# A change to a kernel

A Trainium2 kernel in raw Bass. Each change is traced through the code before it is run; then its result is given, and at the end why.

## The inputs

From the reference program:

~~~python
kernel_name = 'mk_prb_d1_jaxref_r8_989fe9'
_drawn_inputs = setup_inputs
def setup_inputs(seed: int=0):
    np.random.seed(seed)
    _w = jnp.asarray
    def _L0_attn_setup():
        import jax, jax.numpy as jnp
        import numpy as np
        H = 16
        TOPK_RATIO = 0.05
        LN_EPS = 1e-05
        def _layernorm(t, gamma, beta):
            mu = t.mean(-1, keepdims=True)
            var = t.var(-1, keepdims=True)
            return (t - mu) * jax.lax.rsqrt(var + LN_EPS) * gamma + beta
        key = jax.random.key(seed)
        ks = jax.random.split(key, 4)
        B, N, C = (2, 256, 128)
        x = jax.random.normal(ks[0], (B, N, C), dtype=jnp.float32)
        Wqkv = jax.random.normal(ks[1], (3 * C, C), dtype=jnp.float32) * (1.0 / np.sqrt(C))
        Wproj = jax.random.normal(ks[2], (C, C), dtype=jnp.float32) * (1.0 / np.sqrt(C))
        return {'x': x, 'Wqkv': Wqkv, 'bqkv': jnp.zeros((3 * C,), jnp.float32), 'q_gamma': jnp.ones((C // H,), jnp.float32), 'q_beta': jnp.zeros((C // H,), jnp.float32), 'k_gamma': jnp.ones((C // H,), jnp.float32), 'k_beta': jnp.zeros((C // H,), jnp.float32), 'alpha': jnp.full((H,), 0.5, jnp.float32), 'Wproj': Wproj, 'bproj': jnp.zeros((C,), jnp.float32)}
    _L0_attn_in = _L0_attn_setup()
    def _L0_ffn_setup():
        import jax, jax.numpy as jnp
        import numpy as np
        NUM_OPS, B, T, D = (8, 8, 64, 128)
        key = jax.random.key(seed)
        k1, k2, k3, k4 = jax.random.split(key, 4)
        x = jax.random.normal(k1, (B, T, D), dtype=jnp.float32)
        W = jax.random.normal(k2, (NUM_OPS, D, D), dtype=jnp.float32) * 0.02
        b = jnp.zeros((NUM_OPS, D), dtype=jnp.float32)
        logits = 0.001 * jax.random.normal(k3, (NUM_OPS,), dtype=jnp.float32)
        u = jax.random.uniform(k4, (NUM_OPS,), dtype=jnp.float32, minval=1e-06, maxval=1.0 - 1e-06)
        return {'x': x, 'W': W, 'b': b, 'logits': logits, 'u': u}
    _L0_ffn_in = _L0_ffn_setup()
    _d = {'L0_attn_x': _L0_attn_in['x'], 'L0_attn_Wqkv': _L0_attn_in['Wqkv'], 'L0_attn_bqkv': _L0_attn_in['bqkv'], 'L0_attn_q_gamma': _L0_attn_in['q_gamma'], 'L0_attn_q_beta': _L0_attn_in['q_beta'], 'L0_attn_k_gamma': _L0_attn_in['k_gamma'], 'L0_attn_k_beta': _L0_attn_in['k_beta'], 'L0_attn_alpha': _L0_attn_in['alpha'], 'L0_attn_Wproj': _L0_attn_in['Wproj'], 'L0_attn_bproj': _L0_attn_in['bproj'], 'L0_ffn_W': _L0_ffn_in['W'], 'L0_ffn_b': _L0_ffn_in['b'], 'L0_ffn_logits': _L0_ffn_in['logits'], 'L0_ffn_u': _L0_ffn_in['u']}
    _x0 = _d['L0_attn_x']
    _d['L0_attn_x'] = jax.random.normal(jax.random.fold_in(jax.random.key(seed), 1), (32, 256, 128), dtype=_x0.dtype)
    del _x0
    return _d
def setup_inputs(seed=0):
    import zlib
    import numpy as np
    out = dict(_drawn_inputs(seed))
    spreads = {'L0_attn_bqkv': (0.0, 0.1),
     'L0_attn_q_gamma': (1.0, 0.2),
     'L0_attn_q_beta': (0.0, 0.1),
     'L0_attn_k_gamma': (1.0, 0.2),
     'L0_attn_k_beta': (0.0, 0.8),
     'L0_attn_alpha': (0.5, 0.6),
     'L0_attn_bproj': (0.0, 0.1),
     'L0_ffn_b': (0.0, 0.1)}
    factors = {}
    for name, (base, spread) in spreads.items():
        noise = np.random.default_rng([zlib.crc32(name.encode()), seed]).standard_normal(out[name].shape)
        drawn = base * np.exp(spread * noise) if base else spread * noise
        out[name] = jnp.asarray(drawn.astype(out[name].dtype))
    for name, factor in factors.items():
        out[name] = (out[name] * factor).astype(out[name].dtype)
    return out
~~~

## The kernel

This version passes the check below. Parts that the changes do not touch are left out, as marked.

~~~python
from contextlib import ExitStack
import numpy as np
import concourse.bass as bass
from concourse import mybir
F32 = mybir.dt.float32
BF16 = mybir.dt.bfloat16
ALU = mybir.AluOpType
ACT = mybir.ActivationFunctionType
AX_X = mybir.AxisListType.X
P = 128
H = 16
D = 8
C = H * D
N = 256
NT = N // P
TOPK = max(1, int(N * 0.05))
LN_EPS = 1e-5
SUM_EPS = 1e-8
Z_EPS = 1e-6
SCORE_SCALE = float(1.0 / np.sqrt(np.float32(D)))
UNITS = H // 2
TILES = 4
QUADS = H // 4
VW = 32
VA = D + 1
REMOVED = -1.0
HUGE = float(2 ** 40)
PARTS = 3
SLOTS = [(0, 0), (0, 1), (0, 2), (1, 0), (1, 1), (1, 2), (2, 0), (2, 1)]
SLOTS_OF = ((slice(0, 3), slice(3, 6), slice(6, 8)), (slice(0, 8, 3), slice(1, 8, 3), slice(2, 8, 3)))
ROWS = len(SLOTS) * D
POOL_TILES = 3
RING = 8
FIRST = 2
X_STEPS = 5
QK_STEPS = 3
def wait(engine, semaphore, value):
    if isinstance(value, int) and value <= 0:
        return None
    return engine.wait_ge(semaphore, value)
def wait_alone(engine, semaphore, value, passed):
    w = wait(engine, semaphore, value)
    if w is not None:
        w.then_inc(passed, 1)
def build(nc, x, Wqkv, bqkv, q_gamma, q_beta, k_gamma, k_beta, alpha, Wproj, bproj, W, bW, logits, u, y):
    B = x.shape[0]
    OPS = W.shape[0]
# ... lines 48 to 51 left out
    scratch = nc.dram_tensor("part_slots", (2, H * ROWS, N), BF16, kind="Internal").ap()
    x_t = x.rearrange("b (t p) c -> b p t c", p=P)
    y_t = y.rearrange("b (t p) c -> b p t c", p=P)
    def exists(batch):
        return not isinstance(batch, int) or 0 <= batch < B
    with ExitStack() as ctx:
        def sb(name, shape, dt=F32):
            return ctx.enter_context(nc.sbuf_tensor(name, shape, dt))
        def ps(name, shape, dt=F32):
            return ctx.enter_context(nc.psum_tensor(name, shape, dt))
        def sem(name):
            return ctx.enter_context(nc.semaphore(name))
        ident = sb("ident", [P, P])
# ... lines 65 to 69 left out
        w_qk = sb("w_qk", [P, 2 * C])
        w_v = sb("w_v", [P, C])
        w_proj = sb("w_proj", [P, C])
        w_mean = sb("w_mean", [P, 2 * H])
        b_row = sb("b_row", [1, 3 * C])
        b_mean = sb("b_mean", [1, 2 * H])
        b_out = sb("b_out", [1, C])
        w_ops = sb("w_ops", [P, OPS, C])
        b_ops = sb("b_ops", [1, OPS, C])
        w_sel = sb("w_sel", [P, C])
        b_sel = sb("b_sel", [1, C])
        gate = sb("gate", [P, 12, OPS])
        gamma_in = sb("gamma_in", [P, 2, D])
        beta_in = sb("beta_in", [P, 2, D])
        gamma = sb("gamma", [P, 2, H, D])
        beta = sb("beta", [P, 2, H, D])
        mix = sb("mix", [P, 4, H])
        x_sb = sb("x_sb", [P, 2, NT, C])
# ... lines 88 to 136 left out
        proj = sb("proj", [P, NT, C])
        out_sb = sb("out_sb", [P, NT, C])
        score_ps = ps("score_ps", [P, 2, 2, NT, N])
        turn_ps = ps("turn_ps", [P, 2, NT, N])
        pv_ps = ps("pv_ps", [P, 512])
        work_ps = ps("work_ps", [P, 512])
        names = """const_loaded w_loaded x_loaded res_loaded y_stored pool_const pool_step setup_v setup_a setup_p gate_step
            scores_ready top_ready rest_ready next_ready drop_ready e8_ready waits_passed
            exp_done below_pool below_act turn_ready turn_copied pv_ready pv_copied
            x_stats x_mean x_rsqrt_step x_rsqrt_ready x_newton xn_ready
            w_xT xT_copied w_qk_ready sq_ready raw_ready ss_ready qk_rsqrt_step qk_rsqrt_ready qk_newton
            n_step qkn_ready w_qkT qkT_copied part_ready residue_ready slots_written first_loaded slots_loaded
            dmax_ready dsub_ready dexp_ready ksum_ready krec_ready feat_ready
            w_v_ready v_copied w_kv kv_ready w_qfT qfT_copied w_lin linz_step lin_ready
            w_ffn ffn_copied base_ready
            w_turn den_step osp_ready osum_ready w_osT osT_copied w_proj_ready proj_copied
            y_ready""".split()
        s = {n: sem(n) for n in names}
        block = ctx.enter_context(nc.Block())
        def iterations(engine, body):
            first, last = 2, B - 2
            for it in range(-2, first):
                body(it, it % 2)
            with engine.Fori(first, last - 1, 2) as i:
                body(i, 0)
                body(i + 1, 1)
            for it in range(last, B + 2):
                body(it, it % 2)
        assert B % 2 == 0 and B >= 6
        @block.sync
        def _(sp):
            for i, src in enumerate((Wqkv[0:P], Wqkv[P:2 * P], Wqkv[2 * P:3 * P], Wproj)):
                sp.dma_start(w_in[:, i, :], src).then_inc(s["w_loaded"], 16)
            for b in range(2):
                sp.dma_start(x_sb[:, b], x_t[b]).then_inc(s["x_loaded"], 16)
            sp.dma_start(b_row[:, :], bqkv.rearrange("(o c) -> o c", o=1)).then_inc(s["const_loaded"], 16)
            sp.dma_start(b_out[:, :], bproj.rearrange("(o c) -> o c", o=1)).then_inc(s["const_loaded"], 16)
            for i, (g_in, b_in) in enumerate(((q_gamma, q_beta), (k_gamma, k_beta))):
                sp.dma_start(gamma_in[:, i, :], g_in.partition_broadcast(P)).then_inc(s["const_loaded"], 16)
                sp.dma_start(beta_in[:, i, :], b_in.partition_broadcast(P)).then_inc(s["const_loaded"], 16)
            sp.dma_start(mix[:, 0, :], alpha.partition_broadcast(P)).then_inc(s["const_loaded"], 16)
            sp.dma_start(gate[:, 0, :], logits.partition_broadcast(P)).then_inc(s["const_loaded"], 16)
            sp.dma_start(gate[:, 1, :], u.partition_broadcast(P)).then_inc(s["const_loaded"], 16)
            sp.dma_start(w_ops[:, :, :], W.rearrange("o d e -> d o e")).then_inc(s["const_loaded"], 16)
            sp.dma_start(b_ops[:, :, :], bW.rearrange("(a o) e -> a o e", a=1)).then_inc(s["const_loaded"], 16)
            def store(it):
                if exists(it - 2):
                    wait_alone(sp, s["y_ready"], it - 1, s["waits_passed"])
                    sp.dma_start(y_t[it - 2], out_sb[:]).then_inc(s["y_stored"], 16)
            def body(it, par):
                nxt = 1 - par
                if exists(it + 2) and not (isinstance(it, int) and it < 0):
                    wait_alone(sp, s["xn_ready"], NT * (it + 1), s["waits_passed"])
                    sp.dma_start(x_sb[:, par], x_t[it + 2]).then_inc(s["x_loaded"], 16)
                if exists(it):
                    wait_alone(sp, s["base_ready"], it, s["waits_passed"])
                    sp.dma_start(x_res[:], x_t[it]).then_inc(s["res_loaded"], 16)
                if exists(it + 1):
                    wait_alone(sp, s["first_loaded"], 32 * (it + 1), s["waits_passed"])
                    wait_alone(sp, s["slots_loaded"], 32 * (it + 1), s["waits_passed"])
                    for p in range(PARTS):
                        wait_alone(sp, s["part_ready"], PARTS * (it + 1) + p + 1, s["waits_passed"])
                        for side in range(2):
                            slots = SLOTS_OF[side][p]
                            n = len(range(len(SLOTS))[slots])
                            dst = scratch[side].rearrange("(c s) n -> c s n", c=C)[:, slots]
                            sp.dma_start(dst, part[:, p, side, :].unsqueeze(1).to_broadcast([P, n, N])).then_inc(
                                s["slots_written"], 16)
                    wait_alone(sp, s["slots_written"], 16 * 2 * PARTS * (it + 2), s["waits_passed"])
                    wait_alone(sp, s["scores_ready"], UNITS * it, s["waits_passed"])
                    for units, loaded in ((slice(0, FIRST), "first_loaded"), (slice(FIRST, UNITS), "slots_loaded")):
                        for side, dst in enumerate((q_slots, k_slots)):
                            sp.dma_start(dst[:, nxt, units],
                                         scratch[side].rearrange("(g p) n -> p g n", p=P)[:, units]).then_inc(
                                             s[loaded], 16)
                store(it)
            iterations(sp, body)
            sp.wait_ge(s["y_stored"], 16 * B)
        @block.gpsimd
        def _(pool):
            def select(out, op, fill, base_, pattern, mult, n):
                pool.wait_ge(s["pool_step"], n)
                return nc.gpsimd.affine_select(out=out, in_=out, compare_op=op, fill=fill, base=base_,
                                               pattern=pattern, channel_multiplier=mult)
            nc.gpsimd.memset(ident[:], 0.0).then_inc(s["pool_step"], 1)
            nc.gpsimd.memset(minus_huge[:], 0.0).then_inc(s["pool_step"], 1)
            nc.gpsimd.memset(own_head[:], 1.0).then_inc(s["pool_step"], 1)
            nc.gpsimd.memset(ones_row[:], 1.0).then_inc(s["pool_const"], 1)
            nc.gpsimd.memset(v_aug[:], 0.0).then_inc(s["pool_step"], 1)
            select(ident[:], ALU.not_equal, 1.0, 0, [[-1, P]], 1, 4).then_inc(s["pool_const"], 1)
            select(minus_huge[:], ALU.not_equal, -HUGE, 0, [[-1, P]], 1, 4).then_inc(s["pool_const"], 1)
            select(own_head[:], ALU.is_ge, 0.0, 0, [[-D, H], [0, VA]], 1, 4).then_inc(s["pool_step"], 1)
            select(own_head[:], ALU.is_ge, 0.0, D - 1, [[D, H], [0, VA]], -1, 5).then_inc(s["pool_const"], 1)
            for par in range(2):
                nc.gpsimd.memset(v_aug[:, par, :, :, D:VA], 1.0).then_inc(s["pool_const"], 1)
            nc.gpsimd.memset(top[:], 0.0).then_inc(s["pool_const"], 1)
            nc.gpsimd.memset(eps_row[:], 0.0).then_inc(s["pool_step"], 1)
            pool.wait_ge(s["pool_step"], 6)
            nc.gpsimd.memset(eps_row[:, :, D:VA], Z_EPS).then_inc(s["pool_const"], 1)
            pool.wait_ge(s["setup_v"], 5)
            gb = gamma[:].rearrange("p a h d -> p (a h d)")
            bb = beta[:].rearrange("p a h d -> p (a h d)")
            def halves(ap):
                return ap.rearrange("p (t f) -> p t f", t=NT)
            def heads(ap):
                return ap.rearrange("p (g d) -> p g d", d=D)
            def spread(ap):
                return ap.unsqueeze(2).to_broadcast([P, NT * 2 * H, D])
            def refine(rsqrt, kind, n):
                v, r, half, out = (rsqrt[:, i] for i in range(4))
                nc.gpsimd.tensor_tensor(half, half, v, ALU.mult).then_inc(s[kind + "_newton"], 1)
                wait_alone(pool, s[kind + "_newton"], n + 1, s["waits_passed"])
                nc.gpsimd.tensor_scalar(half, half, -1.0, 1.5, ALU.mult, ALU.add).then_inc(s[kind + "_newton"], 1)
                pool.wait_ge(s[kind + "_newton"], n + 2)
                nc.gpsimd.tensor_tensor(out, r, half, ALU.mult).then_inc(s[kind + "_newton"], 1)
            def normalise(it, n):
                if n == 0:
                    pool.wait_ge(s["raw_ready"], it + 2)
                    pool.wait_ge(s["qk_rsqrt_ready"], 2 * (it + 2))
                    refine(qk_rsqrt, "qk", QK_STEPS * (it + 1))
                    pool.wait_ge(s["qk_newton"], QK_STEPS * (it + 2))
                    nc.gpsimd.tensor_tensor(heads(qk_a[:]), heads(qk_raw[:]), spread(qk_rsqrt[:, 3]),
                                            ALU.mult).then_inc(s["n_step"], 1)
                else:
                    pool.wait_ge(s["n_step"], 2 * (it + 1) + n)
                    dst, src, other, op, done = (
                        (qk_b, qk_a, gb, ALU.mult, "n_step"), (qkn, qk_b, bb, ALU.add, "qkn_ready"))[n - 1]
                    nc.gpsimd.tensor_tensor(halves(dst[:]), halves(src[:]),
                                            other.unsqueeze(1).to_broadcast([P, NT, 2 * C]),
                                            op).then_inc(s[done], 1)
            def leave(it, p):
                pool.wait_ge(s["part_ready"], PARTS * (it + 1) + p + 1)
                if p == 0:
                    pool.wait_ge(s["qkT_copied"], it + 2)
                else:
                    pool.wait_ge(s["residue_ready"], 2 * (it + 1) + 1)
                src = qkT[:] if p == 0 else residue[:, 0]
                nc.gpsimd.tensor_tensor(residue[:, p], src, part[:, p], ALU.subtract).then_inc(s["residue_ready"], 1)
            def body(it, par):
                nxt = 1 - par
                for u_ in range(UNITS):
                    g = it * UNITS + u_
                    if u_ == 2 and exists(it + 1):
                        normalise(it, 1)
                    if u_ == 3 and exists(it + 1):
                        normalise(it, 2)
                    if u_ == 4 and exists(it + 1):
                        leave(it, 0)
                    if exists(it if u_ >= 2 else it - 1):
                        r = (u_ - 2) % RING
                        for t in range(POOL_TILES):
                            wait_alone(pool, s["next_ready"], TILES * (g - 2) + t + 1, s["waits_passed"])
                            nc.gpsimd.tensor_scalar(below[:, r, t, :], e[:, r, t, :],
                                                    next8[:, r, t, TOPK - 9:TOPK - 8], None,
                                                    ALU.is_lt).then_inc(s["below_pool"], 1)
                    if u_ == 1 and exists(it + 1):
                        normalise(it, 0)
                    if u_ == 0 and exists(it - 2):
                        pool.wait_ge(s["osp_ready"], NT * (it - 1))
                        pool.wait_ge(s["lin_ready"], it - 1)
                        nc.gpsimd.tensor_tensor(o_sum[:], o_sparse[:], lin[:, par],
                                                ALU.add).then_inc(s["osum_ready"], 1)
                    if u_ == 3 and exists(it - 2):
                        pool.wait_ge(s["proj_copied"], it - 1)
                        wait(pool, s["y_stored"], 16 * (it - 2))
                        nc.gpsimd.tensor_tensor(out_sb[:], proj[:], base[:, par], ALU.add).then_inc(s["y_ready"], 1)
                    if u_ == 3 and exists(it):
                        pool.wait_ge(s["ffn_copied"], it + 1)
                        pool.wait_ge(s["res_loaded"], 16 * (it + 1))
                        wait(pool, s["y_ready"], it - 1)
                        nc.gpsimd.tensor_tensor(base[:, par], ffn[:], x_res[:],
                                                ALU.add).then_inc(s["base_ready"], 1)
                    if u_ == 3 and exists(it + 1):
                        pool.wait_ge(s["dmax_ready"], it + 2)
                        nc.gpsimd.tensor_tensor(heads(d_sub[:]), heads(qkn[:]), spread(d_max[:]),
                                                ALU.subtract).then_inc(s["dsub_ready"], 1)
                    if u_ == 3 and exists(it + 2):
                        pool.wait_ge(s["x_rsqrt_ready"], 2 * (it + 3))
                        n = X_STEPS * (it + 2)
                        refine(x_rsqrt, "x", n)
                        pool.wait_ge(s["x_newton"], n + 3)
                        nc.gpsimd.tensor_tensor(x_shift[:, 0], x_mv[:, :, 0], x_rsqrt[:, 3],
                                                ALU.mult).then_inc(s["x_newton"], 1)
                        wait_alone(pool, s["x_newton"], n + 4, s["waits_passed"])
                        nc.gpsimd.tensor_scalar(x_shift[:, 1], x_shift[:, 0], -1.0, None,
                                                ALU.mult).then_inc(s["x_newton"], 1)
                    if u_ == 5 and exists(it + 1):
                        leave(it, 1)
                    if u_ == 7 and exists(it + 1):
                        pool.wait_ge(s["krec_ready"], it + 2)
                        pool.wait_ge(s["dexp_ready"], 2 * (it + 2))
                        nc.gpsimd.tensor_tensor(k_feat[:].rearrange("p t (h d) -> p (t h) d", d=D),
                                                k_exp[:].rearrange("p t (h d) -> p (t h) d", d=D),
                                                k_rec[:].unsqueeze(2).to_broadcast([P, NT * H, D]),
                                                ALU.mult).then_inc(s["feat_ready"], 1)
            iterations(pool, body)
        @block.vector
        def _(dve):
            step = [0]
            def setup(ins):
                step[0] += 1
                ins.then_inc(s["setup_p"], 1)
                dve.wait_ge(s["setup_p"], step[0])
            dve.wait_ge(s["pool_const"], 8)
            dve.wait_ge(s["setup_a"], 1)
            wq4 = w_qk[:].rearrange("p (g d) -> p g d", d=D)
            setup(nc.vector.tensor_reduce(w_mean[:], wq4, AX_X, ALU.add))
            setup(nc.vector.tensor_scalar(w_mean[:], w_mean[:], 1.0 / D, None, ALU.mult))
            setup(nc.vector.tensor_tensor(wq4, wq4, w_mean[:].unsqueeze(2).to_broadcast([P, 2 * H, D]), ALU.subtract))
            dve.wait_ge(s["const_loaded"], 16 * 11)
            bq4 = b_row[:, 0:2 * C].rearrange("p (g d) -> p g d", d=D)
            setup(nc.vector.tensor_reduce(b_mean[:], bq4, AX_X, ALU.add))
            setup(nc.vector.tensor_scalar(b_mean[:], b_mean[:], 1.0 / D, None, ALU.mult))
            nc.vector.tensor_tensor(bq4, bq4, b_mean[:].unsqueeze(2).to_broadcast([1, 2 * H, D]),
                                    ALU.subtract).then_inc(s["setup_v"], 1)
            dve.wait_ge(s["setup_v"], 1)
            for i, factor in enumerate((SCORE_SCALE, 1.0)):
                for dst, src in ((gamma, gamma_in), (beta, beta_in)):
                    nc.vector.tensor_scalar(dst[:, i], src[:, i].unsqueeze(1).to_broadcast([P, H, D]), factor, None,
                                            ALU.mult).then_inc(s["setup_v"], 1)
            def stage_gate():
                setup(nc.vector.reduce_max(gate[:, 2, 0:1], gate[:, 0, :], AX_X))
                nc.vector.tensor_scalar(gate[:, 3, :], gate[:, 0, :], gate[:, 2, 0:1], None,
                                        ALU.subtract).then_inc(s["setup_v"], 1)
                for i in range(OPS):
                    last = nc.vector.memset(gate[:, 4, i:i + 1], float(OPS - i))
                setup(last)
                dve.wait_ge(s["setup_a"], 2)
                dve.wait_ge(s["setup_v"], 6)
                setup(nc.vector.tensor_scalar(gate[:, 3, :], gate[:, 3, :], gate[:, 5, 1:2], None, ALU.subtract))
                setup(nc.vector.tensor_tensor(gate[:, 3, :], gate[:, 3, :], gate[:, 6, :], ALU.subtract))
                setup(nc.vector.reduce_max(gate[:, 2, 1:2], gate[:, 3, :], AX_X))
                setup(nc.vector.scalar_tensor_tensor(out=gate[:, 7, :], in0=gate[:, 3, :], scalar=gate[:, 2, 1:2],
                                                     in1=gate[:, 4, :], op0=ALU.is_ge, op1=ALU.mult))
                setup(nc.vector.reduce_max(gate[:, 2, 2:3], gate[:, 7, :], AX_X))
                setup(nc.vector.tensor_scalar(gate[:, 8, :], gate[:, 7, :], gate[:, 2, 2:3], None, ALU.is_ge))
                for dst, src, one in ((w_sel, w_ops, gate), (b_sel, b_ops, gate[0:1])):
                    setup(nc.vector.tensor_scalar(dst[:], src[:, 0, :], one[:, 8, 0:1], None, ALU.mult))
                    for i in range(1, OPS):
                        setup(nc.vector.scalar_tensor_tensor(out=dst[:], in0=src[:, i, :], scalar=one[:, 8, i:i + 1],
                                                             in1=dst[:], op0=ALU.mult, op1=ALU.add))
                nc.vector.tensor_tensor(b_out[:], b_out[:], b_sel[:], ALU.add).then_inc(s["setup_v"], 1)
                setup(nc.vector.tensor_scalar(mix[:, 1, :], mix[:, 1, :], 1.0, None, ALU.add))
                setup(nc.vector.reciprocal(mix[:, 2, :], mix[:, 1, :]))
                setup(nc.vector.tensor_scalar(mix[:, 3, :], mix[:, 2, :], -1.0, 1.0, ALU.mult, ALU.add))
            def alone(semaphore, value):
                wait_alone(dve, semaphore, value, s["waits_passed"])
            def body(it, par):
                nxt = 1 - par
                def largest(g, q, t):
                    alone(s["scores_ready"], g + 1)
                    nc.vector.max(top[:, q, t, 1:9], score_ps[:, q, t // 2, t % 2, :]).then_inc(s["top_ready"], 1)
                def remove(u_, t):
                    g1 = it * UNITS + u_ - 1
                    wait(dve, s["next_ready"], TILES * (g1 - 1) + t + 1)
                    alone(s["e8_ready"], g1 + 1)
                    nc.vector.match_replace(rest[:, t, :], e8[:, (u_ - 1) % 2, t, :], e[:, (u_ - 1) % RING, t, :],
                                            REMOVED).then_inc(s["rest_ready"], 1)
                def following(u_, t):
                    alone(s["rest_ready"], TILES * (it * UNITS + u_ - 1) + t + 1)
                    nc.vector.max(next8[:, (u_ - 1) % RING, t, :], rest[:, t, :]).then_inc(s["next_ready"], 1)
                def extra(u_, k):
# ... lines 399 to 406 left out
                    if u_ == 5 and 3 <= k <= 5 and exists(it):
# ... lines 408 to 411 left out
                        if k == 4:
                            dve.wait_ge(s["linz_step"], 2 * it + 1)
                            nc.vector.tensor_tensor(lin_z[:, 1], lin_z[:, 0],
                                                    mix[:, 3, :].unsqueeze(1).to_broadcast([P, NT, H]),
                                                    ALU.mult).then_inc(s["linz_step"], 1)
                        if k == 5:
                            dve.wait_ge(s["linz_step"], 2 * it + 2)
                            nc.vector.tensor_tensor(
                                lin[:, par].rearrange("p t (h d) -> p (t h) d", d=D),
                                work_ps[:, 0:NT * H * VA].rearrange("p (g e) -> p g e", e=VA)[:, :, 0:D],
                                lin_z[:, 1].rearrange("p t h -> p (t h)").unsqueeze(2).to_broadcast([P, NT * H, D]),
                                ALU.mult).then_inc(s["lin_ready"], 1)
                    if u_ == 3 and k == 5 and exists(it + 1):
                        dve.wait_ge(s["qkn_ready"], it + 2)
                        nc.vector.tensor_reduce(d_max[:], qkn[:].rearrange("p (g d) -> p g d", d=D), AX_X,
                                                ALU.max).then_inc(s["dmax_ready"], 1)
                    if u_ in (5, 7) and 1 <= k <= 4 and exists(it - 1):
# ... lines 429 to 431 left out
                        if k == 1:
                            dve.wait_ge(s["w_turn"], NT * (it - 1) + t + 1)
                            nc.vector.scalar_tensor_tensor(out=den[:, 0, t], in0=z[:, nxt, t], scalar=SUM_EPS,
                                                           in1=w[:, :, D], op0=ALU.mult,
                                                           op1=ALU.add).then_inc(s["den_step"], 1)
                        if k == 2:
                            dve.wait_ge(s["den_step"], n + 1)
                            nc.vector.reciprocal(den[:, 1, t], den[:, 0, t]).then_inc(s["den_step"], 1)
                        if k == 3:
                            dve.wait_ge(s["den_step"], n + 2)
                            nc.vector.tensor_tensor(den[:, 2, t], den[:, 1, t], mix[:, 2, :],
                                                    ALU.mult).then_inc(s["den_step"], 1)
                        if k == 4:
                            dve.wait_ge(s["den_step"], n + 3)
                            nc.vector.tensor_tensor(o_sparse[:, t].rearrange("p (h d) -> p h d", d=D), w[:, :, 0:D],
                                                    den[:, 2, t].unsqueeze(2).to_broadcast([P, H, D]),
                                                    ALU.mult).then_inc(s["osp_ready"], 1)
                    if u_ == 1 and exists(it + 2):
                        if k == 0:
                            dve.wait_ge(s["x_loaded"], 16 * (it + 3))
                            for t in range(NT):
                                nc.vector.bn_stats(stats[:, t], x_sb[:, par, t]).then_inc(s["x_stats"], 1)
                        if k == 5:
                            alone(s["x_stats"], NT * (it + 3))
                            for t in range(NT):
                                nc.vector.bn_aggr(x_mv[:, t], stats[:, t]).then_inc(s["x_mean"], 1)
                    if u_ == 5 and exists(it + 1):
                        if k == 5:
                            dve.wait_ge(s["dexp_ready"], 2 * (it + 2))
                            nc.vector.tensor_reduce(k_sum[:], k_exp[:].rearrange("p t (h d) -> p (t h) d", d=D), AX_X,
                                                    ALU.add).then_inc(s["ksum_ready"], 1)
                    if u_ == 6 and exists(it + 1) and k == 5:
                        dve.wait_ge(s["ksum_ready"], it + 2)
                        nc.vector.reciprocal(k_rec[:], k_sum[:]).then_inc(s["krec_ready"], 1)
                if isinstance(it, int) and it == -1:
                    stage_gate()
                for u_ in range(UNITS):
                    g = it * UNITS + u_
                    q = u_ % 2
                    before = exists(it if u_ else it - 1)
                    if exists(it):
                        for t in range(TILES):
                            largest(g, q, t)
                    if before:
                        remove(u_, 0)
                    if exists(it):
                        dve.wait_ge(s["top_ready"], TILES * (g + 1))
                        nc.vector.tensor_tensor(drop[:, q], top[:, q], top[:, q, :, 1:2].to_broadcast(
                            [P, TILES, 9]), ALU.subtract).then_inc(s["drop_ready"], 1)
                    extra(u_, 0)
                    if before:
# ... lines 483 to 501 left out
        def _(act):
            nc.scalar.preload_act_table_set("natural_log_exp_and_others")
            act.wait_ge(s["w_xT"], 1)
            nc.scalar.copy(w_qk[:], work_ps[:, 0:2 * C]).then_inc(s["setup_a"], 1)
            nc.scalar.copy(w_v[:], work_ps[:, 2 * C:3 * C])
            nc.scalar.copy(w_proj[:], work_ps[:, 3 * C:4 * C]).then_inc(s["xT_copied"], 1)
            def stage_gate():
                act.wait_ge(s["setup_v"], 6)
                nc.scalar.activation(gate[:, 9, :], gate[:, 3, :], ACT.Exp,
                                     accum_out=gate[:, 5, 0:1]).then_inc(s["gate_step"], 1)
                nc.scalar.activation(gate[:, 10, :], gate[:, 1, :], ACT.Ln).then_inc(s["gate_step"], 1)
                nc.scalar.activation(mix[:, 1, :], mix[:, 0, :], ACT.Exp, scale=-1.0).then_inc(s["gate_step"], 1)
                act.wait_ge(s["gate_step"], 3)
                nc.scalar.activation(gate[:, 5, 1:2], gate[:, 5, 0:1], ACT.Ln)
                nc.scalar.activation(gate[:, 6, :], gate[:, 10, :], ACT.Ln, scale=-1.0).then_inc(s["setup_a"], 1)
            def rsqrt_steps(rsqrt, log, src, scale, kind, n):
                wait(act, s[kind + "_newton"], (X_STEPS if kind == "x" else QK_STEPS) * n)
                nc.scalar.activation(log, src, ACT.Ln, scale=scale, bias=LN_EPS).then_inc(s[kind + "_rsqrt_step"], 1)
                nc.scalar.activation(rsqrt[:, 0], src, ACT.Identity, scale=scale, bias=LN_EPS).then_inc(
                    s[kind + "_rsqrt_ready"], 1)
                act.wait_ge(s[kind + "_rsqrt_step"], 2 * n + 1)
                nc.scalar.activation(rsqrt[:, 1], log, ACT.Exp, scale=-0.5).then_inc(s[kind + "_rsqrt_step"], 1)
                act.wait_ge(s[kind + "_rsqrt_step"], 2 * n + 2)
                nc.scalar.activation(rsqrt[:, 2], rsqrt[:, 1], ACT.Square, scale=float(0.5 ** 0.5)).then_inc(
                    s[kind + "_rsqrt_ready"], 1)
            def body(it, par):
                nxt = 1 - par
                if isinstance(it, int) and it == -1:
                    stage_gate()
                for u_ in range(UNITS):
                    g = it * UNITS + u_
                    if exists(it if u_ >= 4 else it - 1):
                        wait(act, s["pv_ready"], it * QUADS + (u_ - 8) // 2 + 1)
                        for hh in range(2):
                            act.wait_ge(s["turn_ready"], 2 * (g - 4) + hh + 1)
                            nc.scalar.activation(kept[:, u_ % 4, hh], turn_ps[:, hh], ACT.Relu).then_inc(
                                s["turn_copied"], 1)
# ... lines 539 to 592 left out
                    if u_ == 4 and exists(it + 1):
                        act.wait_ge(s["dsub_ready"], it + 2)
                        sub = d_sub[:].rearrange("p (t a c) -> p t a c", t=NT, a=2)
                        for side, dst, factor in ((0, q_exp[:, nxt], 1.0 / SCORE_SCALE), (1, k_exp[:], 1.0)):
                            nc.scalar.activation(dst, sub[:, :, side, :], ACT.Exp,
                                                 scale=factor).then_inc(s["dexp_ready"], 1)
                    if u_ == 2 and exists(it - 2):
                        act.wait_ge(s["w_proj_ready"], it - 1)
# ... lines 601 to 612 left out
                    if u_ == 6 and exists(it + 2):
                        act.wait_ge(s["w_xT"], it + 4)
                        nc.scalar.copy(xnT[:, par], work_ps[:, 0:N]).then_inc(s["xT_copied"], 1)
                    if u_ == 7 and exists(it + 2):
                        act.wait_ge(s["w_qk_ready"], it + 3)
                        nc.scalar.activation(qk_sq[:], work_ps[:], ACT.Square).then_inc(s["sq_ready"], 1)
                        wait(act, s["n_step"], 2 * (it + 2))
                        nc.scalar.copy(qk_raw[:], work_ps[:]).then_inc(s["raw_ready"], 1)
            iterations(act, body)
        @block.tensor
        def _(pe):
            mm = nc.tensor.matmul
            pe.wait_ge(s["w_loaded"], 16 * 4)
            pe.wait_ge(s["pool_const"], 8)
            for i in range(4):
                last = nc.tensor.transpose(work_ps[:, i * P:(i + 1) * P], w_in[:, i, :], ident[:])
            last.then_inc(s["w_xT"], 1)
            def body(it, par):
                nxt = 1 - par
                def scores(u_):
# ... lines 633 to 675 left out
                def sums(u_):
                    t = (u_ - 5) // 2
                    pe.wait_ge(s["pv_copied"], QUADS * it + (t if exists(it) else 0))
                    if t:
                        pe.wait_ge(s["osp_ready"], NT * (it - 1) + t)
                    for q in range(QUADS):
                        last = nc.tensor.transpose(pv_ps[:, q * P:(q + 1) * P],
                                                   oT[:, nxt, q, t * P:(t + 1) * P], ident[:])
                    last.then_inc(s["w_turn"], 1)
                def early(u_):
# ... lines 686 to 707 left out
                            last = mm(dst, ones_row[:], b_row[:, 2 * C:3 * C], start=False, stop=True)
                        last.then_inc(s["w_v_ready"], 1)
                    if u_ == 7 and exists(it + 2):
                        pe.wait_ge(s["xT_copied"], it + 4)
                        if isinstance(it, int) and it == -2:
                            pe.wait_ge(s["setup_v"], 1)
                        for t in range(NT):
                            dst = work_ps[:, t * 2 * C:(t + 1) * 2 * C]
                            mm(dst, xnT[:, par, t * P:(t + 1) * P], w_qk[:], start=True, stop=False)
                            last = mm(dst, ones_row[:], b_row[:, 0:2 * C], start=False, stop=True)
                        last.then_inc(s["w_qk_ready"], 1)
                def late(u_):
                    if u_ == 0 and exists(it):
                        if exists(it + 1):
                            pe.wait_ge(s["raw_ready"], it + 2)
                        else:
                            pe.wait_ge(s["v_copied"], it + 1)
                        pe.wait_ge(s["setup_v"], 7)
                        for t in range(NT):
                            dst = work_ps[:, t * C:(t + 1) * C]
# ... lines 728 to 786 left out
_NAMES = ["L0_attn_x", "L0_attn_Wqkv", "L0_attn_bqkv", "L0_attn_q_gamma", "L0_attn_q_beta", "L0_attn_k_gamma",
          "L0_attn_k_beta", "L0_attn_alpha", "L0_attn_Wproj", "L0_attn_bproj", "L0_ffn_W", "L0_ffn_b",
          "L0_ffn_logits", "L0_ffn_u"]
def kernel(**inputs):
# ... lines 791 to 794 left out
    for name in _NAMES:
        a = np.ascontiguousarray(inputs[name])
        arrays[f"in_{name}"] = a
        args.append(nc.dram_tensor(f"in_{name}", a.shape, mybir.dt.from_np(a.dtype), kind="ExternalInput").ap())
    shape = arrays["in_L0_attn_x"].shape
    args.append(nc.dram_tensor("out_y", shape, F32, kind="ExternalOutput").ap())
# ... lines 801 to 804 left out
~~~

## The check

Each version is built for the chip and then run in the instruction-level simulator with its race detector on. The run must end, and the outputs must be finite and agree with the reference within bounds. A version can fail by a data race, a semaphore race, a deadlock, NaN or inf, wrong values, a read of memory that it has not written, or a refusal by the build. The simulator fills memory that was never written with NaN and refuses most reads of bytes that still belong to an earlier tile.

## Change 1, to the kernel above

~~~diff
--- before.py
+++ after.py
@@ -140,7 +140,7 @@
         turn_ps = ps("turn_ps", [P, 2, NT, N])
         pv_ps = ps("pv_ps", [P, 512])
         work_ps = ps("work_ps", [P, 512])
-        names = """const_loaded w_loaded x_loaded res_loaded y_stored pool_const pool_step setup_v setup_a setup_p gate_step
+        names = """const_loaded w_loaded x_loaded res_loaded y_stored pool_const pool_step ident_ready setup_v setup_a setup_p gate_step
             scores_ready top_ready rest_ready next_ready drop_ready e8_ready waits_passed
             exp_done below_pool below_act turn_ready turn_copied pv_ready pv_copied
             x_stats x_mean x_rsqrt_step x_rsqrt_ready x_newton xn_ready
@@ -165,15 +165,15 @@
         assert B % 2 == 0 and B >= 6
         @block.sync
         def _(sp):
+            sp.dma_start(x_sb[:, 0], x_t[0]).then_inc(s["x_loaded"], 16)
             for i, src in enumerate((Wqkv[0:P], Wqkv[P:2 * P], Wqkv[2 * P:3 * P], Wproj)):
                 sp.dma_start(w_in[:, i, :], src).then_inc(s["w_loaded"], 16)
-            for b in range(2):
-                sp.dma_start(x_sb[:, b], x_t[b]).then_inc(s["x_loaded"], 16)
             sp.dma_start(b_row[:, :], bqkv.rearrange("(o c) -> o c", o=1)).then_inc(s["const_loaded"], 16)
             sp.dma_start(b_out[:, :], bproj.rearrange("(o c) -> o c", o=1)).then_inc(s["const_loaded"], 16)
             for i, (g_in, b_in) in enumerate(((q_gamma, q_beta), (k_gamma, k_beta))):
                 sp.dma_start(gamma_in[:, i, :], g_in.partition_broadcast(P)).then_inc(s["const_loaded"], 16)
                 sp.dma_start(beta_in[:, i, :], b_in.partition_broadcast(P)).then_inc(s["const_loaded"], 16)
+            sp.dma_start(x_sb[:, 1], x_t[1]).then_inc(s["x_loaded"], 16)
             sp.dma_start(mix[:, 0, :], alpha.partition_broadcast(P)).then_inc(s["const_loaded"], 16)
             sp.dma_start(gate[:, 0, :], logits.partition_broadcast(P)).then_inc(s["const_loaded"], 16)
             sp.dma_start(gate[:, 1, :], u.partition_broadcast(P)).then_inc(s["const_loaded"], 16)
@@ -219,11 +219,11 @@
                 return nc.gpsimd.affine_select(out=out, in_=out, compare_op=op, fill=fill, base=base_,
                                                pattern=pattern, channel_multiplier=mult)
             nc.gpsimd.memset(ident[:], 0.0).then_inc(s["pool_step"], 1)
+            select(ident[:], ALU.not_equal, 1.0, 0, [[-1, P]], 1, 1).then_inc(s["ident_ready"], 1)
             nc.gpsimd.memset(minus_huge[:], 0.0).then_inc(s["pool_step"], 1)
             nc.gpsimd.memset(own_head[:], 1.0).then_inc(s["pool_step"], 1)
             nc.gpsimd.memset(ones_row[:], 1.0).then_inc(s["pool_const"], 1)
             nc.gpsimd.memset(v_aug[:], 0.0).then_inc(s["pool_step"], 1)
-            select(ident[:], ALU.not_equal, 1.0, 0, [[-1, P]], 1, 4).then_inc(s["pool_const"], 1)
             select(minus_huge[:], ALU.not_equal, -HUGE, 0, [[-1, P]], 1, 4).then_inc(s["pool_const"], 1)
             select(own_head[:], ALU.is_ge, 0.0, 0, [[-D, H], [0, VA]], 1, 4).then_inc(s["pool_step"], 1)
             select(own_head[:], ALU.is_ge, 0.0, D - 1, [[D, H], [0, VA]], -1, 5).then_inc(s["pool_const"], 1)
@@ -233,7 +233,6 @@
             nc.gpsimd.memset(eps_row[:], 0.0).then_inc(s["pool_step"], 1)
             pool.wait_ge(s["pool_step"], 6)
             nc.gpsimd.memset(eps_row[:, :, D:VA], Z_EPS).then_inc(s["pool_const"], 1)
-            pool.wait_ge(s["setup_v"], 5)
             gb = gamma[:].rearrange("p a h d -> p (a h d)")
             bb = beta[:].rearrange("p a h d -> p (a h d)")
             def halves(ap):
@@ -259,6 +258,8 @@
                                             ALU.mult).then_inc(s["n_step"], 1)
                 else:
                     pool.wait_ge(s["n_step"], 2 * (it + 1) + n)
+                    if isinstance(it, int) and it == -1:
+                        pool.wait_ge(s["setup_v"], 5)
                     dst, src, other, op, done = (
                         (qk_b, qk_a, gb, ALU.mult, "n_step"), (qkn, qk_b, bb, ALU.add, "qkn_ready"))[n - 1]
                     nc.gpsimd.tensor_tensor(halves(dst[:]), halves(src[:]),
@@ -337,23 +338,24 @@
                 step[0] += 1
                 ins.then_inc(s["setup_p"], 1)
                 dve.wait_ge(s["setup_p"], step[0])
-            dve.wait_ge(s["pool_const"], 8)
-            dve.wait_ge(s["setup_a"], 1)
-            wq4 = w_qk[:].rearrange("p (g d) -> p g d", d=D)
-            setup(nc.vector.tensor_reduce(w_mean[:], wq4, AX_X, ALU.add))
-            setup(nc.vector.tensor_scalar(w_mean[:], w_mean[:], 1.0 / D, None, ALU.mult))
-            setup(nc.vector.tensor_tensor(wq4, wq4, w_mean[:].unsqueeze(2).to_broadcast([P, 2 * H, D]), ALU.subtract))
-            dve.wait_ge(s["const_loaded"], 16 * 11)
-            bq4 = b_row[:, 0:2 * C].rearrange("p (g d) -> p g d", d=D)
-            setup(nc.vector.tensor_reduce(b_mean[:], bq4, AX_X, ALU.add))
-            setup(nc.vector.tensor_scalar(b_mean[:], b_mean[:], 1.0 / D, None, ALU.mult))
-            nc.vector.tensor_tensor(bq4, bq4, b_mean[:].unsqueeze(2).to_broadcast([1, 2 * H, D]),
-                                    ALU.subtract).then_inc(s["setup_v"], 1)
-            dve.wait_ge(s["setup_v"], 1)
-            for i, factor in enumerate((SCORE_SCALE, 1.0)):
-                for dst, src in ((gamma, gamma_in), (beta, beta_in)):
-                    nc.vector.tensor_scalar(dst[:, i], src[:, i].unsqueeze(1).to_broadcast([P, H, D]), factor, None,
-                                            ALU.mult).then_inc(s["setup_v"], 1)
+            def stage_weights():
+                dve.wait_ge(s["pool_const"], 7)
+                dve.wait_ge(s["setup_a"], 1)
+                wq4 = w_qk[:].rearrange("p (g d) -> p g d", d=D)
+                setup(nc.vector.tensor_reduce(w_mean[:], wq4, AX_X, ALU.add))
+                setup(nc.vector.tensor_scalar(w_mean[:], w_mean[:], 1.0 / D, None, ALU.mult))
+                setup(nc.vector.tensor_tensor(wq4, wq4, w_mean[:].unsqueeze(2).to_broadcast([P, 2 * H, D]), ALU.subtract))
+                dve.wait_ge(s["const_loaded"], 16 * 11)
+                bq4 = b_row[:, 0:2 * C].rearrange("p (g d) -> p g d", d=D)
+                setup(nc.vector.tensor_reduce(b_mean[:], bq4, AX_X, ALU.add))
+                setup(nc.vector.tensor_scalar(b_mean[:], b_mean[:], 1.0 / D, None, ALU.mult))
+                nc.vector.tensor_tensor(bq4, bq4, b_mean[:].unsqueeze(2).to_broadcast([1, 2 * H, D]),
+                                        ALU.subtract).then_inc(s["setup_v"], 1)
+                dve.wait_ge(s["setup_v"], 1)
+                for i, factor in enumerate((SCORE_SCALE, 1.0)):
+                    for dst, src in ((gamma, gamma_in), (beta, beta_in)):
+                        nc.vector.tensor_scalar(dst[:, i], src[:, i].unsqueeze(1).to_broadcast([P, H, D]), factor, None,
+                                                ALU.mult).then_inc(s["setup_v"], 1)
             def stage_gate():
                 setup(nc.vector.reduce_max(gate[:, 2, 0:1], gate[:, 0, :], AX_X))
                 nc.vector.tensor_scalar(gate[:, 3, :], gate[:, 0, :], gate[:, 2, 0:1], None,
@@ -463,9 +465,11 @@
                     if u_ == 6 and exists(it + 1) and k == 5:
                         dve.wait_ge(s["ksum_ready"], it + 2)
                         nc.vector.reciprocal(k_rec[:], k_sum[:]).then_inc(s["krec_ready"], 1)
-                if isinstance(it, int) and it == -1:
-                    stage_gate()
                 for u_ in range(UNITS):
+                    if isinstance(it, int) and (it, u_) == (-2, 2):
+                        stage_weights()
+                    if isinstance(it, int) and (it, u_) == (-1, 4):
+                        stage_gate()
                     g = it * UNITS + u_
                     q = u_ % 2
                     before = exists(it if u_ else it - 1)
@@ -526,9 +530,9 @@
                     s[kind + "_rsqrt_ready"], 1)
             def body(it, par):
                 nxt = 1 - par
-                if isinstance(it, int) and it == -1:
-                    stage_gate()
                 for u_ in range(UNITS):
+                    if isinstance(it, int) and (it, u_) == (-1, 4):
+                        stage_gate()
                     g = it * UNITS + u_
                     if exists(it if u_ >= 4 else it - 1):
                         wait(act, s["pv_ready"], it * QUADS + (u_ - 8) // 2 + 1)
@@ -623,7 +627,7 @@
         def _(pe):
             mm = nc.tensor.matmul
             pe.wait_ge(s["w_loaded"], 16 * 4)
-            pe.wait_ge(s["pool_const"], 8)
+            pe.wait_ge(s["ident_ready"], 1)
             for i in range(4):
                 last = nc.tensor.transpose(work_ps[:, i * P:(i + 1) * P], w_in[:, i, :], ident[:])
             last.then_inc(s["w_xT"], 1)
@@ -711,6 +715,7 @@
                         pe.wait_ge(s["xT_copied"], it + 4)
                         if isinstance(it, int) and it == -2:
                             pe.wait_ge(s["setup_v"], 1)
+                            pe.wait_ge(s["pool_const"], 7)
                         for t in range(NT):
                             dst = work_ps[:, t * 2 * C:(t + 1) * 2 * C]
                             mm(dst, xnT[:, par, t * P:(t + 1) * P], w_qk[:], start=True, stop=False)
~~~

### Trace

1. The hunks, in order.
- `names`: adds the semaphore `ident_ready`.
- sync: `x_sb[:, 0]` is loaded before the weights, and `x_sb[:, 1]` after the gamma and beta loads. Semaphore `x_loaded`.
- gpsimd: the `ident` select moves up, waits `pool_step` 1 and raises `ident_ready` instead of `pool_const`.
- gpsimd: the `setup_v` 5 wait moves from before the loop into `normalise`, n = 1 and 2, at it = -1.
- vector: the weight centring becomes `stage_weights` at (-2, 2), with `pool_const` 7. `stage_gate` moves to (-1, 4).
- scalar: `stage_gate` moves to (-1, 4).
- tensor: the wait on `pool_const` 8 before the setup transposes becomes one on `ident_ready` 1. `pool_const` 7 is waited at (-2, 7), in `early`.

2. Counts of the Pool constants. `pool_step` rises for `ident`, `minus_huge`, `own_head` and `v_aug`, which is 4, then the first `own_head` select gives 5 and the `eps_row` memset gives 6. The waits of 4, 5 and 6 keep their meaning. `pool_const` rises for `ones_row`, `minus_huge`, the second `own_head` select, two `v_aug` memsets, `top` and `eps_row`: 7. Both printed waits ask for 7, so no printed wait expects an eighth.

3. Can the early select see an unfinished `ident`, or a 1 from another memset? The select reads and rewrites what the memset wrote, and same-engine waits are often required, by the Trainium skill's Bass page, so the wait matters. `select(..., 1, 1)` issues `pool.wait_ge(s["pool_step"], 1)` when only the `ident` memset has been issued; the other increments come later on that same queue. Only that memset can satisfy it. `ident_ready` then has one increment, and TensorE waits for it before the first transpose. It is a fresh name in the list that makes `s`, and the list has about seventy names against the 256 semaphores on the core, of which some are reserved.

4. What lost cover on TensorE? Formerly `pool_const` 8 came before everything. Now the setup transposes and the x work before (-2, 7) have only `ident`. `ones_row` is first printed as read in the `w_qk` products at (-2, 7):
`pe.wait_ge(s["setup_v"], 1)`
`pe.wait_ge(s["pool_const"], 7)`
Both stand before the matmuls. The guard of the V product is left out, but its batch follows from `v_copied`: `late` at (it, 0) asks for it + 1 at the last batch, so V of batch 0 is likely made in body -1, behind that wait on the same queue. Users of `minus_huge`, `eps_row` and `own_head` belong to it >= 0 as far as printed.

5. ScalarE once inherited the Pool constants through `w_xT`. Its initial copies read only `work_ps`. At (-2, 7) it waits `w_qk_ready` 1, raised after TensorE's `pool_const` 7, so anything it writes to `v_aug` from it = -1 is ordered after the memsets. For VectorE, `top` is written at it >= 0, after `stage_weights` waited for 7.

6. x loads. The trip (-2, 1) waits `x_loaded` 16, the trip (-1, 1) waits 32. Could the second load's increments satisfy the 16 early? The Trainium skill's DMA page warns that two DMAs in flight on one semaphore may mix their partial increments, and no wait separates these two. That hazard was in the sequence earlier too, with the loads adjacent; here nine more DMAs lie between them on the sync queue. The exposure is not widened, but this is not a guarantee of order either, and it stays as residual risk. Totals are unchanged: two x loads, four weights for 64, and 2 + 4 + 3 + 2 = 11 constants for 176.

7. Does VectorE touch anything unloaded before (-2, 2)? At it = -2 only `exists(it + 2)` work runs among the printed extras: at u_ = 1, k = 0, `bn_stats` on `x_sb[:, 0]` after 16, and at k = 5 `bn_aggr` after `x_stats` 2. Neither reads weights or constants. Lines 399 to 406 are left out.

8. `stage_weights` at (-2, 2). It waits `setup_a` 1, raised by ScalarE's first copy, which needs only `w_xT` 1. The Sync queue issues all constant loads before its loop, and at it = -2 its body has nothing to wait for. No cycle arises. The five `setup` steps number 1 to 5 on `setup_p`; `stage_gate` continues from there because the Python counter follows trace order. Each stage is traced once: `isinstance(it, int)` excludes the loop variable, and the tuples match one trip. `w_qk` is read at (-2, 7) after `setup_v` 1, raised behind the subtract.

9. Pool without its early `setup_v` 5. Body -2 runs the x refinement at u_ = 3, guarded by `x_rsqrt_ready` 2, which follows ScalarE's read of `x_mv` after VectorE's statistics. It needs no gamma. `normalise` needs `exists(it + 1)`, so the first trip is it = -1: n = 0 uses no gamma, n = 1 reads `gb`, n = 2 reads `bb`, and both of the latter wait for 5. `setup_v` rises on VectorE only, 1 then 2 to 5, then 6 and 7 in `stage_gate`; one queue raises it, so 5 cannot be met out of turn. Later trips inherit this.

10. Deadlock between the two `stage_gate` calls? VectorE at (-1, 4) raises `setup_v` 6 and then waits `setup_a` 2. ScalarE at (-1, 4) waits 6 and gives 2. Each must first finish u_ = 0 to 3 of body -1. VectorE there needs `x_loaded` 32, `x_stats` 4 and, at u_ = 3, k = 5, `qkn_ready` 1. That comes from Pool at u_ = 3 (n = 2), needing `raw_ready` 1, `qk_rsqrt_ready` 2 and `setup_v` 5. If ScalarE makes the rsqrt before its u_ = 4, the chain ends. Pool's next wait, `dmax_ready` 1, is given by VectorE still at u_ = 3. ScalarE's printed `dsub_ready` wait stands at u_ = 4 after the stage. Lines 539 to 592 of its body are left out; nothing printed makes ScalarE before u_ = 4 need VectorE after it.

11. Consumers of the gate. TensorE's `late` at (0, 0) waits `setup_v` 7 before the selected FFN; `w_sel` and `b_out` precede that increment. `mix[:, 2]` and `mix[:, 3]` are read by VectorE, in the printed lines at it >= 0, after the last `setup` wait. Their inputs `gate` and `mix` are covered by `const_loaded` 176 in `stage_weights`, and for ScalarE through `setup_v` 6.

12. `work_ps` at start. The first x transposes in `late` overwrite part of what ScalarE's three setup copies read. The wait there is left out. The removed Pool wait reached only `setup_a` 1, the first copy, so it was never the cover for the other two, and the printed `w_xT` and `xT_copied` counts (one setup step, then it + 4 at body -2 giving 2) agree with each other.

13. Weighing: no printed line shows a race, a lost count or a cycle. The riskiest new access is TensorE reading `ones_row` and centred weights after a much shorter start, closed by the two waits at (-2, 7); next is the paired `stage_gate`, which closes on the printed dependencies. The forecast is a pass, with residual risk in the unseen lines of the ScalarE body and the shared `x_loaded`.

Verdict before the run: it passes the check (chance of passing: 85 in 100).

### Result

The version failed with a semaphore race.

~~~text
SemaphoreRace: SP (I-63) increments semaphore 102:x_loaded from 16 to 32 and is not ordered after DVE (I-1093)'s wait for it >= 16, which can be met by SP (I-52) (incremented it to 16) and also by this update: on hardware the wait may pass after either.
~~~

## Trying a fix

The message's 16 is VectorE's wait at (-2, 1): `x_loaded` 16 * (it + 3). SP's I-52 loads `x_sb[:, 0]`; I-63, ten constant and weight DMAs later, loads `x_sb[:, 1]` and raises 16 to 32. Step 6 names this shared count, but calls the exposure unwidened. Previously VectorE passed `const_loaded` 176 before that wait, covering constants queued behind both x loads. Moving that wait into `stage_weights` at (-2, 2) removed the cover. Nothing now orders I-63's increments after VectorE's wait or after I-52's increments: queue order does not order completions across engines, so partial increments may mix. The repair can supply one such order. An SP wait for 16 directly before the second load does, keeps the late centring, and leaves the weight loads and first constants ahead of it.

~~~diff
--- before.py
+++ after.py
@@ -174,4 +174,5 @@
                 sp.dma_start(gamma_in[:, i, :], g_in.partition_broadcast(P)).then_inc(s["const_loaded"], 16)
                 sp.dma_start(beta_in[:, i, :], b_in.partition_broadcast(P)).then_inc(s["const_loaded"], 16)
+            wait_alone(sp, s["x_loaded"], 16, s["waits_passed"])
             sp.dma_start(x_sb[:, 1], x_t[1]).then_inc(s["x_loaded"], 16)
             sp.dma_start(mix[:, 0, :], alpha.partition_broadcast(P)).then_inc(s["const_loaded"], 16)
~~~

SP reaches the second load only after all 16 increments of the first, so the update to 32 follows every increment that VectorE counted. The first load needs nothing else, so no cycle arises; `x_loaded` totals stay unchanged, and no printed line waits on `waits_passed`. The third load still stands behind SP's `part_ready` waits of body -1. Remaining risk is a second race in left-out lines, exposed by the later setup and hidden by this stop; a pass is more likely. Chance of passing: 83 in 100.

The patched version passed the check.

The pass confirms that ordering the second x load after the first removes the reported race. It does not show how a chip behaves, since the patched version was not run on one. The patch cures the fault and keeps the late centring. It gives up an overlap: the second x load and the five constant loads behind it, from `mix` to `b_ops`, are now issued only after the first x load has landed.

## Why change 1 failed

With two DMA loads on one semaphore, the second one's increment, which a `wait_ge` does not count, is safe only when it is ordered after the wait or after the counted increments, or when the waiting engine already knows that the counted load has landed. By the Trainium skill's DMA page each engine's increment is a strongly ordered write. The constant loads onto 128 partitions likely use all 16 engines, so `const_loaded` 176 vouched for both x loads. Without that cover `bn_stats` could read stale `x_sb` on a chip; the ten DMAs between may make it less likely.

The trace in hindsight. Step 6 went wrong. It stated the rule and found that "no wait separates these two", then closed with "That hazard was in the sequence earlier too" and "The exposure is not widened". It assumed the old kernel had the same exposure, without asking what VectorE had waited for before (-2, 1). The diff shows `dve.wait_ge(s["const_loaded"], 16 * 11)` leaving the code before the loop for a point after the x wait. Step 13 then ranked the hazard as mere residual risk, and its "no printed line shows a race" was false for the same reason.

Step 6 also miscounts: ten DMAs lie between the loads, four weights, `b_row`, `b_out` and four gamma and beta, not nine. Step 7 counts the wait of 16 as a proper guard and so repeats the error. Step 3's "about seventy" names is 77, with no effect.

The patched version supplies the missing order on the sync queue, with a wait for 16 before the second load, and leaves VectorE's later setup as the change placed it.

To carry over. When a change moves a setup wait past a first-trip wait on a DMA semaphore, check whether the moved wait was what ensured that every load already issued on that semaphore had landed. If it was, and nothing else shows the waiting engine that the counted loads have landed or orders the later load's increments after the wait or after the counted ones, two loads in flight make the lower count ambiguous.
